# A change to a kernel

A Trainium2 kernel in Tile for eight cores. Each change is traced through the code before it is run; then its result is given, and at the end why.

## The inputs

From the reference program:

~~~python
kernel_name = 'mk_xattn_ffn_d1_seqx_r8_9f8753'
~~~

The reference program's inputs, by name, type and shape, before any split over the cores:

~~~text
x: bfloat16 [8, 256, 128]
ctx_512: bfloat16 [8, 1601, 64]
L0_xattn_Wq: bfloat16 [128, 128]
L0_xattn_bq: bfloat16 [128]
L0_xattn_Wk: bfloat16 [64, 128]
L0_xattn_bk: bfloat16 [128]
L0_xattn_Wv: bfloat16 [64, 128]
L0_xattn_bv: bfloat16 [128]
L0_ffn_norm_weight: bfloat16 [128]
L0_ffn_router_w: bfloat16 [8, 128]
L0_ffn_sw1: bfloat16 [128, 512]
L0_ffn_sb1: bfloat16 [512]
L0_ffn_sw2: bfloat16 [512, 128]
L0_ffn_sb2: bfloat16 [128]
L0_ffn_ew1: bfloat16 [8, 128, 512]
L0_ffn_eb1: bfloat16 [8, 512]
L0_ffn_ew2: bfloat16 [8, 512, 128]
L0_ffn_eb2: bfloat16 [8, 128]
~~~

## The kernel

This version passes the check below.

~~~python
import concourse.bass as bass
from concourse import mybir
from concourse.libnrt import (
    PhysicalAddress,
    get_dma_mask_from_physical,
    logical_to_physical_core_id,
)
BF = mybir.dt.bfloat16
F32 = mybir.dt.float32
ALU = mybir.AluOpType
ACT = mybir.ActivationFunctionType
X = mybir.AxisListType.X
LK = 1601
NT = 13
LAST = LK - 12 * 128
def input_shard_spec():
    ax = ("core_a", "core_b", "hbm")
    return {"x": (ax, None, None), "ctx_512": (ax, None, None)}
def kernel(tc, ins, outs):
    nc = tc.nc
    pe, act, dve, pool_e, sp = nc.tensor, nc.scalar, nc.vector, nc.gpsimd, nc.sync
    ins = {k: v[tuple(slice(None) for _ in v.shape)] for k, v in ins.items()}
    out = outs[0][:, :, :]
    x, ctx = ins["x"], ins["ctx_512"]
    ET = mybir.EngineType
    def row(name):
        return ins[name].rearrange("(o f) -> o f", o=1)
    with (
        nc.allow_non_contiguous_dma(reason="small vectors"),
        tc.sbuf_pool(name="sb", bufs=1) as sb,
        tc.sbuf_pool(name="rot", bufs=4) as rot,
        tc.psum_pool(name="psA", bufs=4) as psA,
        tc.psum_pool(name="psB", bufs=3) as psB,
        tc.psum_pool(name="psC", bufs=1) as psC,
        tc.manual_schedule(engines={ET.PE, ET.Activation, ET.DVE, ET.Pool}),
    ):
        x_sb = sb.tile([128, 2, 128], BF, name="x_sb")
        ctx_sb = sb.tile([128, NT + 1, 64], BF, name="ctx_sb")
        wq = sb.tile([128, 128], BF, name="wq")
        wk = sb.tile([128, 128], BF, name="wk")
        bq = sb.tile([128, 1], BF, name="bq")
        wvb = sb.tile([65, 129], BF, name="wvb")
        vec = sb.tile([128, 128], BF, name="vec")
        cb2 = sb.tile([128, 128], BF, name="cb2")
        b1r = sb.tile([128, 512], BF, name="b1r")
        w1s = [sb.tile([128, n, 512], BF, name=f"w1_{k}") for k, n in enumerate((1, 2, 2, 2, 2))]
        w2s = [sb.tile([128, n, 4, 128], BF, name=f"w2_{k}") for k, n in enumerate((1, 2, 2, 2, 2))]
        def load_experts(g):
            if g == 0:
                sp.dma_start(out=w1s[0][:, 0, :], in_=ins["L0_ffn_sw1"])
                sp.dma_start(
                    out=w2s[0][:, 0, :, :], in_=ins["L0_ffn_sw2"].rearrange("(p b) o -> p b o", b=4)
                )
            else:
                es = slice(2 * g - 2, 2 * g)
                sp.dma_start(out=w1s[g][:], in_=ins["L0_ffn_ew1"][es].rearrange("e d h -> d e h"))
                sp.dma_start(
                    out=w2s[g][:], in_=ins["L0_ffn_ew2"][es].rearrange("e (p b) o -> p e b o", b=4)
                )
        warm = sb.tile([128, 512], BF, name="warm")
        dve.memset(warm[:], 0.0)
        dve.memset(wk[64:128, :], 0.0)
        dve.memset(vec[:], 0.0)
        dve.memset(cb2[:], 0.0)
        act.preload_act_table_set("natural_log_exp_and_others")
        sp.dma_start(out=x_sb[:], in_=x[0].rearrange("(p i) d -> p i d", i=2))
        pool_e.dma_start(out=wq[:], in_=ins["L0_xattn_Wq"])
        pool_e.memset(ctx_sb[0:LAST, 13, :], 0.0)
        sp.dma_start(out=wk[0:64, :], in_=ins["L0_xattn_Wk"])
        sp.dma_start(
            out=ctx_sb[:, 0:12, :], in_=ctx[0, 0:1536, :].rearrange("(p j) d -> p j d", j=12)
        )
        pool_e.memset(b1r[:], 0.0)
        sp.dma_start(out=bq[:], in_=ins["L0_xattn_bq"].rearrange("(p f) -> p f", f=1))
        sp.dma_start(out=ctx_sb[0:LAST, 12, :], in_=ctx[0, 1536:LK, :])
        sp.dma_start(out=wvb[0:64, 0:128], in_=ins["L0_xattn_Wv"])
        sp.dma_start(out=wvb[64:65, 0:128], in_=row("L0_xattn_bv"))
        sp.dma_start(out=vec[0:8, :], in_=ins["L0_ffn_router_w"])
        sp.dma_start(out=vec[8:9, :], in_=row("L0_ffn_norm_weight"))
        sp.dma_start(out=b1r[0:8, :], in_=ins["L0_ffn_eb1"])
        sp.dma_start(out=b1r[8:9, :], in_=row("L0_ffn_sb1"))
        load_experts(1)
        load_experts(2)
        sp.dma_start(out=cb2[0:8, :], in_=ins["L0_ffn_eb2"])
        sp.dma_start(out=cb2[8:9, :], in_=row("L0_ffn_sb2"))
        load_experts(3)
        load_experts(4)
        load_experts(0)
        ident = sb.tile([128, 128], BF, name="ident")
        identf = sb.tile([128, 128], F32, name="identf")
        ctxT = sb.tile([65, NT * 128], BF, name="ctxT")
        ctx65 = sb.tile([128, NT, 65], BF, name="ctx65")
        cbarT = sb.tile([65, 2, 128], F32, name="cbarT")
        wvf = sb.tile([65, 129], F32, name="wvf")
        eps = sb.tile([128, 1], F32, name="eps")
        eps2 = sb.tile([128, 1], F32, name="eps2")
        every = sb.tile([128, 8, 256], BF, name="every")
        comb = sb.tile([128, 2, 128], F32, name="comb")
        corr = sb.tile([128, 128], F32, name="corr")
        r8 = sb.tile([128, 2, 8], F32, name="r8")
        pool_e.memset(ident[:], 0.0)
        pool_e.affine_select(
            out=ident[:], in_=ident[:], compare_op=ALU.not_equal, fill=1.0, base=0,
            pattern=[[-1, 128]], channel_multiplier=1,
        )
        act.activation(ctxT[64:65, :], warm[64:65, 0:1].to_broadcast([1, NT * 128]), ACT.Exp)
        dve.memset(eps[:], 1e-5)
        dve.memset(eps2[:], 1e-13)
        dve.memset(wvb[0:64, 128:129], 0.0)
        dve.memset(wvb[64:65, 128:129], 1.0)
        pool_e.memset(ctx65[:, :, 64:65], 1.0)
        pool_e.tensor_copy(ctx65[:, 0:4, 0:64], ctx_sb[:, 0:4, :])
        pool_e.tensor_copy(ctx65[:, 4:8, 0:64], ctx_sb[:, 4:8, :])
        pool_e.tensor_copy(ctx65[:, 8:12, 0:64], ctx_sb[:, 8:12, :])
        pool_e.tensor_copy(ctx65[0:LAST, 12, 0:64], ctx_sb[0:LAST, 12, :])
        pool_e.tensor_copy(wvf[:], wvb[:])
        pool_e.tensor_copy(identf[:], ident[:])
        pool_e.memset(comb[:], 0.0)
        pool_e.memset(comb[:, :, 8:9], 1.0)
        pool_e.memset(corr[:], 0.0)
        pool_e.memset(every[:], 0.0)
        pool_e.memset(r8[:], -1.0)
        def warm_up(*widths):
            wp = psC.tile([128, 512], F32, name="wp", tag="c")
            for w in widths:
                pe.matmul(wp[:, 0:w], lhsT=warm[:, 0:128], rhs=warm[:, 0:w], start=True, stop=True)
        warm_up(512, 512, 512, 512, 512, 128)
        st = sb.tile([128, 2, 6], F32, name="st")
        mv = sb.tile([128, 2, 2], F32, name="mv")
        rstd = sb.tile([128, 2], F32, name="rstd")
        xn = sb.tile([128, 2, 128], BF, name="xn")
        xnT = sb.tile([128, 256], BF, name="xnT")
        qs = sb.tile([128, 256], BF, name="qs")
        m_sb = sb.tile([128, 128], BF, name="m_sb")
        bqk = sb.tile([128, 1], F32, name="bqk")
        wqkT = sb.tile([128, 256], BF, name="wqkT")
        def ctx_t(a, b, tp=None, o=0):
            tp = tp or psA.tile([128, 1024], BF, name="tp", tag="a")
            for j in range(a, b):
                n = LAST if j == 12 else 128
                pe.transpose(
                    tp[:, (o + j - a) * 128 : (o + j - a) * 128 + n],
                    ctx_sb[0:n, j : j + 2, :].rearrange("p j d -> p (j d)"), ident[0:n, 0:n],
                )
            return tp
        def ctx_copy(tp, a, b):
            w = min(LK, b * 128) - a * 128
            dve.tensor_copy(ctxT[0:64, a * 128 : a * 128 + w], tp[0:64, 0:w])
        def ln1(i):
            dve.bn_stats(out=st[:, i, :], in_=x_sb[:, i, :])
            dve.bn_aggr(out=mv[:, i, :], in_=st[:, i, :])
            act.activation(rstd[:, i : i + 1], mv[:, i, 1:2], ACT.Ln, bias=eps[:])
            act.activation(rstd[:, i : i + 1], rstd[:, i : i + 1], ACT.Exp, scale=-0.5)
        def ln1_apply(i):
            dve.tensor_scalar(
                xn[:, i, :], x_sb[:, i, :], mv[:, i, 0:1], rstd[:, i : i + 1],
                op0=ALU.subtract, op1=ALU.mult,
            )
        def query_t(i):
            xp = psC.tile([128, 128], BF, name="xp", tag="c")
            pe.transpose(xp[:], xn[:, i, :], ident[:])
            return xp
        def query_copy(i, xp):
            dve.tensor_copy(xnT[:, i * 128 : (i + 1) * 128], xp[:])
        def query(i):
            qp = psC.tile([128, 128], F32, name="qp", tag="c")
            pe.matmul(
                qp[:], lhsT=m_sb[:], rhs=xnT[:, i * 128 : (i + 1) * 128], start=True, stop=True
            )
            return qp
        ln1(0)
        wp1 = psB.tile([128, 256], BF, name="wp1", tag="b")
        pe.transpose(wp1[:, 0:128], wq[:], ident[:])
        pe.transpose(wp1[:, 128:256], wk[:], ident[:])
        act.copy(wqkT[:], wp1[:])
        ln1(1)
        ln1_apply(0)
        warm_up(256)
        tp0 = ctx_t(0, 2)
        xp = query_t(0)
        mp = psB.tile([128, 129], F32, name="mp", tag="b")
        pe.matmul(mp[:, 0:128], lhsT=wqkT[:, 0:128], rhs=wqkT[:, 128:256], start=True, stop=True)
        pe.matmul(mp[:, 128:129], lhsT=wqkT[:, 128:256], rhs=bq[:], start=True, stop=True)
        ctx_t(2, 4, tp0, 2)
        query_copy(0, xp)
        act.copy(m_sb[:], mp[:, 0:128])
        act.copy(bqk[:], mp[:, 128:129])
        ln1_apply(1)
        ctx_copy(tp0, 0, 4)
        tp1 = ctx_t(4, 6)
        qp = query(0)
        act.activation(qs[:, 0:128], qp[:], ACT.Identity, bias=bqk[:])
        ctx_t(6, 8, tp1, 2)
        ctx_copy(tp1, 4, 8)
        pT = sb.tile([128, 2, NT, 128], BF, name="pT")
        groups = ((0, 4), (4, 8), (8, 12), (12, 13))
        def exps(i, g):
            a, b = groups[g]
            n0 = LAST if a == 12 else 128
            sp_ = psB.tile([128, 512], F32, name="sp_", tag="b")
            for j in range(a, b):
                n = LAST if j == 12 else 128
                pe.matmul(
                    sp_[0:n, (j - a) * 128 : (j - a + 1) * 128],
                    lhsT=ctxT[:, j * 128 : j * 128 + n], rhs=qs[0:65, i * 128 : (i + 1) * 128],
                    start=True, stop=True,
                )
            act.activation(
                pT[0:n0, i, a:b, :],
                sp_[0:n0, 0 : 128 * (b - a)].rearrange("p (j q) -> p j q", q=128), ACT.Exp,
            )
        cbs, ovs = {}, {}
        def pv(i, g):
            a, b = groups[g]
            if g == 0:
                cbs[i] = psA.tile([65, 128], F32, name="cb", tag="a")
            for j in range(a, b):
                n = LAST if j == 12 else 128
                pe.matmul(
                    cbs[i][:], lhsT=ctx65[0:n, j, :], rhs=pT[0:n, i, j, :],
                    start=(j == 0), stop=(j == 12),
                )
        def attn(i):
            dve.tensor_copy(cbarT[:, i, :], cbs[i][:])
            ovs[i] = psA.tile([128, 129], F32, name="ov", tag="a")
            pe.matmul(ovs[i][:], lhsT=cbarT[:, i, :], rhs=wvf[:], start=True, stop=True)
        x2 = sb.tile([128, 2, 128], F32, name="x2")
        rs = sb.tile([128, 2], F32, name="rs")
        xn2 = sb.tile([128, 2, 128], F32, name="xn2")
        st2 = sb.tile([128, 2, 6], F32, name="st2")
        mv2 = sb.tile([128, 2, 2], F32, name="mv2")
        rstd2 = sb.tile([128, 2], F32, name="rstd2")
        vT = sb.tile([128, 9], F32, name="vT")
        hT = sb.tile([128, 256], BF, name="hT")
        hTf = sb.tile([128, 256], F32, name="hTf")
        def residual(i):
            dve.reciprocal(rs[:, i : i + 1], ovs[i][:, 128:129])
            residual2(i)
        def residual2(i):
            dve.scalar_tensor_tensor(
                x2[:, i, :], ovs[i][:, 0:128], rs[:, i : i + 1], x_sb[:, i, :],
                op0=ALU.mult, op1=ALU.add,
            )
        def stats2(i):
            dve.bn_stats(out=st2[:, i, :], in_=x2[:, i, :])
            dve.bn_aggr(out=mv2[:, i, :], in_=st2[:, i, :])
        def norm_act(i):
            act.activation(
                rstd2[:, i : i + 1], mv2[:, i, 1:2], ACT.Ln, bias=eps2[:], scale=1.0 + 1e-8
            )
            act.activation(rstd2[:, i : i + 1], rstd2[:, i : i + 1], ACT.Exp, scale=-0.5)
        def norm_dve(i):
            dve.tensor_scalar(
                xn2[:, i, :], x2[:, i, :], mv2[:, i, 0:1], rstd2[:, i : i + 1],
                op0=ALU.subtract, op1=ALU.mult,
            )
        def normed(i):
            qsl = slice(i * 128, (i + 1) * 128)
            hp = psB.tile([128, 128], F32, name="hp", tag="b")
            pe.transpose(hp[:], xn2[:, i, :], identf[:])
            act.activation(hT[:, qsl], hp[:], ACT.Copy, scale=vT[:, 8:9])
            yield
            act.activation(hTf[:, qsl], hp[:], ACT.Copy, scale=vT[:, 8:9])
            yield
        pr = sb.tile([128, 2, 8], F32, name="pr")
        t8 = sb.tile([128, 2, 8], F32, name="t8")
        pm = sb.tile([128, 2, 8], F32, name="pm")
        den = sb.tile([128, 2], F32, name="den")
        cT = sb.tile([128, 256], BF, name="cT")
        def router(i):
            lg = psC.tile([128, 8], F32, name="lg", tag="c")
            pe.matmul(
                lg[:], lhsT=hTf[:, i * 128 : (i + 1) * 128], rhs=vT[:, 0:8], start=True, stop=True
            )
            yield
            act.activation(pr[:, i, :], lg[:], ACT.Exp, scale=-1.0)
            yield
            dve.tensor_scalar(pr[:, i, :], pr[:, i, :], 1.0, None, op0=ALU.add)
            yield
            dve.reciprocal(pr[:, i, :], pr[:, i, :])
            yield
            dve.max(out=t8[:, i, :], in_=pr[:, i, :])
            yield
            dve.tensor_copy(r8[:, i, 0:2], t8[:, i, 0:2])
            dve.scalar_tensor_tensor(
                den[:, i : i + 1], t8[:, i, 0:1], 1e-6, t8[:, i, 1:2], op0=ALU.add, op1=ALU.add
            )
            yield
            dve.match_replace(
                out=pm[:, i, :], in_to_replace=r8[:, i, :], in_values=pr[:, i, :], imm_value=-2.0
            )
            dve.reciprocal(den[:, i : i + 1], den[:, i : i + 1])
            yield
            dve.scalar_tensor_tensor(
                comb[:, i, 0:8], pm[:, i, :], 0.0, pr[:, i, :], op0=ALU.is_lt, op1=ALU.mult
            )
            yield
            dve.tensor_scalar(
                comb[:, i, 0:8], comb[:, i, 0:8], den[:, i : i + 1], None, op0=ALU.mult
            )
            yield
        def comb_t(i):
            cp = psC.tile([128, 128], F32, name="cp", tag="c")
            pe.transpose(cp[:], comb[:, i, :], identf[:])
            act.copy(cT[:, i * 128 : (i + 1) * 128], cp[:])
        b1f = sb.tile([128, 4, 9], F32, name="b1f")
        b1h = sb.tile([128, 4, 9], BF, name="b1h")
        nb1 = sb.tile([128, 4, 9], F32, name="nb1")
        acc = sb.tile([128, 2, 128], F32, name="acc")
        mine = sb.tile([128, 2, 128], BF, name="mine")
        def weights(e):
            k, s = (0, 0) if e == 8 else (e // 2 + 1, e % 2)
            return w1s[k][:, s, :].rearrange("d (p b) -> d b p", b=4), w2s[k][:, s, :, :]
        def pair_weights(e):
            w1e, w2e = w1s[e // 2 + 1], w2s[e // 2 + 1]
            return w1e[:].rearrange("d s (p b) -> d s b p", b=4), w2e[:]
        def act_blocks(e):
            return 1 if e in (0, 1) else 3 if e in (4, 5, 8) else 2
        class Pair:
            def __init__(self, e):
                self.e = e
                self.hps, self.hs, self.eo = {}, {}, None
            def up(self, i):
                w1e, _ = pair_weights(self.e)
                self.hps[i] = [
                    psA.tile([128, 2, 2, 128], F32, name="hps", tag="a") for _ in range(2)
                ]
                for s in range(2):
                    for b in range(4):
                        pe.matmul(
                            self.hps[i][b // 2][:, s, b % 2, :], lhsT=w1e[:, s, b, :],
                            rhs=hT[:, i * 128 : (i + 1) * 128], start=True, stop=True,
                        )
            def relu(self, i):
                e, na = self.e, act_blocks(self.e)
                self.hs[i] = rot.tile([128, 4, 2, 128], BF, name="hs", tag="hs")
                for s in range(2):
                    for b in range(na):
                        act.activation(
                            self.hs[i][:, b, s, :], self.hps[i][0][:, s, b, :], ACT.Relu,
                            bias=b1f[:, b, e + s : e + s + 1],
                        )
                for h, lo, hi in ((1, 2, 4), (0, na, 2)):
                    if lo < hi:
                        dve.tensor_tensor(
                            self.hs[i][:, lo:hi, :, :].rearrange("p b s q -> p s b q"),
                            self.hps[i][h][:, :, lo - 2 * h : hi - 2 * h, :],
                            nb1[:, lo:hi, e : e + 2].rearrange("p b s -> p s b").unsqueeze(3)
                            .to_broadcast([128, 2, hi - lo, 128]),
                            op=ALU.max,
                        )
            def down(self, i):
                _, w2e = pair_weights(self.e)
                if self.eo is None:
                    self.eo = psB.tile([128, 2, 2, 128], F32, name="eo", tag="b")
                for s in range(2):
                    for b in range(4):
                        pe.matmul(
                            self.eo[:, s, i, :], lhsT=self.hs[i][:, b, s, :], rhs=w2e[:, s, b, :],
                            start=(b == 0), stop=(b == 3),
                        )
            def combine(self):
                e = self.e
                part = rot.tile([128, 2, 2, 128], F32, name="part2", tag="part2")
                dve.tensor_tensor(
                    part[:], self.eo[:],
                    comb[:, :, e : e + 2].rearrange("p i s -> p s i").unsqueeze(3)
                    .to_broadcast([128, 2, 2, 128]),
                    op=ALU.mult,
                )
                for s in range(2):
                    pool_e.tensor_tensor(
                        acc[:], (x2 if e + s == 0 else acc)[:], part[:, s, :, :], op=ALU.add
                    )
        class Job:
            def __init__(self, e):
                self.e = e
                self.na = act_blocks(e)
            def up(self):
                w1e, _ = weights(self.e)
                self.hs = rot.tile([128, 4, 256], BF, name="hs", tag="hs")
                self.hps = [psA.tile([128, 2, 256], F32, name="hps", tag="a") for _ in range(2)]
                for b in range(4):
                    pe.matmul(
                        self.hps[b // 2][:, b % 2, :], lhsT=w1e[:, b, :], rhs=hT[:],
                        start=True, stop=True,
                    )
            def relu(self):
                na = self.na
                for h, lo, hi in ((1, max(na, 2), 4), (0, na, 2)):
                    if lo < hi:
                        dve.tensor_tensor(
                            self.hs[:, lo:hi, :], self.hps[h][:, lo - 2 * h : hi - 2 * h, :],
                            nb1[:, lo:hi, self.e : self.e + 1].to_broadcast([128, hi - lo, 256]),
                            op=ALU.max,
                        )
                for b in range(na):
                    act.activation(
                        self.hs[:, b, :], self.hps[b // 2][:, b % 2, :], ACT.Relu,
                        bias=b1f[:, b, self.e : self.e + 1],
                    )
            def down(self):
                _, w2e = weights(self.e)
                self.eo = psB.tile([128, 2, 128], F32, name="eo", tag="b")
                for i in range(2):
                    for b in range(4):
                        pe.matmul(
                            self.eo[:, i, :], lhsT=self.hs[:, b, i * 128 : (i + 1) * 128],
                            rhs=w2e[:, b, :], start=(b == 0), stop=(b == 3 and self.e != 8),
                        )
                    if self.e == 8:
                        pe.matmul(
                            self.eo[:, i, :], lhsT=cT[:, i * 128 : (i + 1) * 128], rhs=cb2c[:],
                            start=False, stop=True,
                        )
            def combine(self, how="pool"):
                e = self.e
                if how == "add":
                    dve.tensor_tensor(acc[:], self.eo[:], acc[:], op=ALU.add)
                elif how == "pool":
                    part = rot.tile([128, 2, 128], F32, name="part", tag="part")
                    dve.tensor_tensor(
                        part[:], self.eo[:], comb[:, :, e : e + 1].to_broadcast([128, 2, 128]),
                        op=ALU.mult,
                    )
                    pool_e.tensor_tensor(
                        acc[:], (x2 if e == 0 else acc)[:], part[:], op=ALU.add
                    )
                else:
                    for i in range(2):
                        dve.scalar_tensor_tensor(
                            (mine if how == "out" else acc)[:, i, :], self.eo[:, i, :],
                            comb[:, i, e : e + 1], acc[:, i, :], op0=ALU.mult, op1=ALU.add,
                        )
        cb2c = sb.tile([128, 128], BF, name="cb2c")
        def fix_biases():
            cp = psC.tile([128, 9], F32, name="cp", tag="c")
            for e in range(9):
                _, w2e = weights(e)
                for b in range(act_blocks(e), 4):
                    pe.matmul(
                        cp[:, e : e + 1], lhsT=w2e[:, b, :], rhs=b1h[:, b, e : e + 1],
                        start=(b == act_blocks(e)), stop=(b == 3),
                    )
            act.copy(corr[:, 0:9], cp[:])
            yield
            cq = psC.tile([128, 128], F32, name="cq", tag="c")
            pe.transpose(cq[:], corr[:], identf[:])
            dve.tensor_tensor(cb2c[:], cq[:], cb2[:], op=ALU.add)
        def load_vectors():
            vtp = psC.tile([128, 128], BF, name="vtp", tag="c")
            pe.transpose(vtp[:], vec[:], ident[:])
            dve.tensor_copy(vT[:], vtp[:, 0:9])
        def load_biases():
            btp = psC.tile([128, 4, 128], BF, name="btp", tag="c")
            b1v = b1r[:].rearrange("e (p b) -> e b p", b=4)
            for b in range(4):
                pe.transpose(btp[:, b, :], b1v[:, b, :], ident[:])
            dve.tensor_copy(b1f[:], btp[:, :, 0:9])
            pool_e.tensor_copy(b1h[:], b1f[:])
            pool_e.tensor_scalar(nb1[:], b1f[:], -1.0, None, op0=ALU.mult)
        gate = tc.collective(replica_groups=[list(range(8))], shared_outs=[every[:]], sems=1)
        cc = gate.__enter__()
        good = sb.tile([128, 2], F32, name="good")
        total = sb.tile([1, 2], F32, name="total")
        bad = sb.tile([1, 1], mybir.dt.int32, name="bad")
        onesf = sb.tile([128, 128], F32, name="onesf")
        pool_e.memset(onesf[:], 1.0)
        def count_bad():
            dve.tensor_scalar(good[:], rs[:], 1e-30, 1e30, op0=ALU.max, op1=ALU.min)
            dve.tensor_tensor(good[:], good[:], rs[:], op=ALU.is_equal)
            yield
            gp = psC.tile([128, 2], F32, name="gp", tag="c")
            pe.matmul(gp[:], lhsT=onesf[:], rhs=good[:], start=True, stop=True)
            yield
            act.copy(total[:], gp[0:1, :])
            pool_e.tensor_tensor(total[:, 0:1], total[:, 0:1], total[:, 1:2], op=ALU.add)
            pool_e.tensor_scalar(bad[:], total[:, 0:1], -1.0, 256.0, op0=ALU.mult, op1=ALU.add)
        def drain(gen, n=99):
            for _ in range(n):
                if next(gen, 0) == 0:
                    return
        exps(0, 0)
        xp = query_t(1)
        query_copy(1, xp)
        tp2 = ctx_t(8, 13)
        exps(0, 1)
        ctx_copy(tp2, 8, 13)
        qp = query(1)
        dve.tensor_scalar(qs[:, 128:256], qp[:], bqk[:], None, op0=ALU.add)
        exps(0, 2)
        pv(0, 0)
        exps(0, 3)
        load_vectors()
        pv(0, 1)
        exps(1, 0)
        load_biases()
        exps(1, 1)
        pv(0, 2)
        pv(0, 3)
        attn(0)
        exps(1, 2)
        residual(0)
        stats2(0)
        pv(1, 0)
        exps(1, 3)
        norm_act(0)
        pv(1, 1)
        pv(1, 2)
        pv(1, 3)
        attn(1)
        dve.reciprocal(rs[:, 1:2], ovs[1][:, 128:129])
        norm_dve(0)
        residual2(1)
        stats2(1)
        warm_up(512, 512)
        h0, h1 = normed(0), normed(1)
        r0, r1, cb, fix = router(0), router(1), count_bad(), fix_biases()
        pa, pb = Pair(0), Pair(2)
        jobs = [Job(e) for e in (4, 5, 6, 8, 7)]
        next(h0)
        norm_act(1)
        pa.up(0)
        next(h0)
        norm_dve(1)
        next(r0)
        pb.up(0)
        pa.relu(0)
        next(h1)
        next(r0)
        pb.relu(0)
        pa.down(0)
        pa.up(1)
        next(h1)
        drain(r0, 3)
        pa.relu(1)
        next(r1)
        pb.down(0)
        pb.up(1)
        next(r1)
        drain(r0, 3)
        pb.relu(1)
        pa.down(1)
        jobs[0].up()
        for _ in range(8):
            drain(r0, 1)
            drain(r1, 1)
        jobs[0].relu()
        pa.combine()
        next(cb)
        pb.down(1)
        jobs[1].up()
        comb_t(0)
        jobs[1].relu()
        jobs[0].down()
        pb.combine()
        jobs[2].up()
        comb_t(1)
        jobs[2].relu()
        jobs[0].combine()
        jobs[1].down()
        next(fix)
        jobs[3].up()
        drain(cb, 1)
        jobs[1].combine()
        jobs[3].relu()
        jobs[2].down()
        drain(fix, 1)
        jobs[4].up()
        drain(cb, 1)
        jobs[4].relu()
        jobs[2].combine()
        jobs[3].down()
        n_bad = nc.values_load(
            bad[:], engines=[ET.PE, ET.Activation, ET.DVE, ET.Pool], min_val=0, max_val=256,
            skip_runtime_bounds_check_because="a count of 256 rows",
        )
        jobs[4].down()
        jobs[3].combine("add")
        jobs[4].combine("out")
        with tc.If(n_bad > 0, preferred_fallthrough_block=False):
            cm = sb.tile([128, 4], F32, name="cm")
            nm = sb.tile([128, 1], BF, name="nm")
            for i in range(2):
                qsl = slice(i * 128, (i + 1) * 128)
                for c in range(4):
                    w = min(512, LK - c * 512)
                    sc = psA.tile([128, 512], F32, name="sc", tag="a")
                    pe.matmul(
                        sc[:, 0:w], lhsT=qs[0:64, qsl], rhs=ctxT[0:64, c * 512 : c * 512 + w],
                        start=True, stop=True,
                    )
                    dve.tensor_reduce(cm[:, c : c + 1], sc[:, 0:w], axis=X, op=ALU.max)
                dve.tensor_reduce(nm[:], cm[:], axis=X, op=ALU.max, negate=True)
                np_ = psB.tile([65, 128], F32, name="np_", tag="b")
                pe.matmul(np_[64:65, :], lhsT=nm[:], rhs=ident[:], start=True, stop=True)
                act.copy(qs[64:65, qsl], np_[64:65, :])
            for i in range(2):
                for g in range(4):
                    exps(i, g)
                    pv(i, g)
                attn(i)
                residual(i)
                stats2(i)
                norm_act(i)
                norm_dve(i)
                drain(normed(i))
                for _ in router(i):
                    pass
                comb_t(i)
            for e in (0, 1, 2, 3, 4, 5, 6, 8, 7):
                job = Job(e)
                job.up()
                job.relu()
                job.down()
                job.combine("pool" if e == 0 else "add" if e == 8 else "out" if e == 7 else "stt")
        ov_out = out.flatten().rearrange("(r p f) -> p r f", r=8, p=128)
        mine_f = mine[:].rearrange("p i f -> p (i f)")
        if True:
            for arm in tc.SwitchCoreId([mybir.EngineType.Pool]):
                rank = arm.logical % 8
                if rank == 0:
                    cc.wait_entry_barrier(synchronizes=[every[:]])
                    inc = 0
                    for r in range(1, 8):
                        src = logical_to_physical_core_id(arm.logical + r, arm.node_id_4)
                        inc += bin(get_dma_mask_from_physical(src, arm.pa.phys)).count("1")
                    cc.wait_inc(cc.sems[0], inc, acquire=[every[:]])
                else:
                    root = logical_to_physical_core_id(arm.logical - rank, arm.node_id_4)
                    pa = PhysicalAddress.from_phys(root, node_id=arm.node_id_4)
                    cc.remote_dma(
                        every[:, rank, :], mine_f, remote_sem=cc.sems[0], pid=pa.pnc,
                        routing_id=pa.rid,
                        dma_engine_mask=get_dma_mask_from_physical(arm.pa.phys, root),
                    )
        gate.__exit__(None, None, None)
        sp.dma_start(out=ov_out[:, 0, :], in_=mine_f)
        sp.dma_start(out=ov_out[:, 1:8, :], in_=every[:, 1:8, :])
~~~

## The check

Each version is built for the chip and then run in the instruction-level simulator with its race detector on. The run must end, and the outputs must be finite and agree with the reference within bounds. A version can fail by a data race, a semaphore race, a deadlock, NaN or inf, wrong values, a read of memory that it has not written, or a refusal by the build. The simulator fills memory that was never written with NaN and refuses most reads of bytes that still belong to an earlier tile. Tile gives a tile its slot at its first write; tiles of one tag take their slots in the order in which the code first writes them, while other ready work may be reordered; a deadlock over slots is found when the kernel is built.

## Change 1, to the kernel above

~~~diff
--- before.py
+++ after.py
@@ -39,7 +39,8 @@
         wq = sb.tile([128, 128], BF, name="wq")
         wk = sb.tile([128, 128], BF, name="wk")
         bq = sb.tile([128, 1], BF, name="bq")
-        wvb = sb.tile([65, 129], BF, name="wvb")
+        wvb = sb.tile([128, 128], BF, name="wvb")
+        bvb = sb.tile([128, 128], BF, name="bvb")
         vec = sb.tile([128, 128], BF, name="vec")
         cb2 = sb.tile([128, 128], BF, name="cb2")
         b1r = sb.tile([128, 512], BF, name="b1r")
@@ -61,11 +62,12 @@
         dve.memset(warm[:], 0.0)
         dve.memset(wk[64:128, :], 0.0)
         dve.memset(vec[:], 0.0)
+        dve.memset(wvb[64:128, :], 0.0)
         dve.memset(cb2[:], 0.0)
         act.preload_act_table_set("natural_log_exp_and_others")
         sp.dma_start(out=x_sb[:], in_=x[0].rearrange("(p i) d -> p i d", i=2))
         pool_e.dma_start(out=wq[:], in_=ins["L0_xattn_Wq"])
-        pool_e.memset(ctx_sb[0:LAST, 13, :], 0.0)
+        pool_e.memset(ctx_sb[:, 12:14, :], 0.0)
         sp.dma_start(out=wk[0:64, :], in_=ins["L0_xattn_Wk"])
         sp.dma_start(
             out=ctx_sb[:, 0:12, :], in_=ctx[0, 0:1536, :].rearrange("(p j) d -> p j d", j=12)
@@ -73,8 +75,8 @@
         pool_e.memset(b1r[:], 0.0)
         sp.dma_start(out=bq[:], in_=ins["L0_xattn_bq"].rearrange("(p f) -> p f", f=1))
         sp.dma_start(out=ctx_sb[0:LAST, 12, :], in_=ctx[0, 1536:LK, :])
-        sp.dma_start(out=wvb[0:64, 0:128], in_=ins["L0_xattn_Wv"])
-        sp.dma_start(out=wvb[64:65, 0:128], in_=row("L0_xattn_bv"))
+        sp.dma_start(out=wvb[0:64, :], in_=ins["L0_xattn_Wv"])
+        sp.dma_start(out=bvb[:], in_=row("L0_xattn_bv").to_broadcast([128, 128]))
         sp.dma_start(out=vec[0:8, :], in_=ins["L0_ffn_router_w"])
         sp.dma_start(out=vec[8:9, :], in_=row("L0_ffn_norm_weight"))
         sp.dma_start(out=b1r[0:8, :], in_=ins["L0_ffn_eb1"])
@@ -89,9 +91,9 @@
         ident = sb.tile([128, 128], BF, name="ident")
         identf = sb.tile([128, 128], F32, name="identf")
         ctxT = sb.tile([65, NT * 128], BF, name="ctxT")
-        ctx65 = sb.tile([128, NT, 65], BF, name="ctx65")
-        cbarT = sb.tile([65, 2, 128], F32, name="cbarT")
-        wvf = sb.tile([65, 129], F32, name="wvf")
+        cbarT = sb.tile([128, 2, 128], BF, name="cbarT")
+        xb = sb.tile([128, 2, 128], F32, name="xb")
+        ones = sb.tile([128, 1], BF, name="ones")
         eps = sb.tile([128, 1], F32, name="eps")
         eps2 = sb.tile([128, 1], F32, name="eps2")
         every = sb.tile([128, 8, 256], BF, name="every")
@@ -103,17 +105,12 @@
             out=ident[:], in_=ident[:], compare_op=ALU.not_equal, fill=1.0, base=0,
             pattern=[[-1, 128]], channel_multiplier=1,
         )
-        act.activation(ctxT[64:65, :], warm[64:65, 0:1].to_broadcast([1, NT * 128]), ACT.Exp)
+        pool_e.memset(ctxT[64:65, :], 1.0)
         dve.memset(eps[:], 1e-5)
         dve.memset(eps2[:], 1e-13)
-        dve.memset(wvb[0:64, 128:129], 0.0)
-        dve.memset(wvb[64:65, 128:129], 1.0)
-        pool_e.memset(ctx65[:, :, 64:65], 1.0)
-        pool_e.tensor_copy(ctx65[:, 0:4, 0:64], ctx_sb[:, 0:4, :])
-        pool_e.tensor_copy(ctx65[:, 4:8, 0:64], ctx_sb[:, 4:8, :])
-        pool_e.tensor_copy(ctx65[:, 8:12, 0:64], ctx_sb[:, 8:12, :])
-        pool_e.tensor_copy(ctx65[0:LAST, 12, 0:64], ctx_sb[0:LAST, 12, :])
-        pool_e.tensor_copy(wvf[:], wvb[:])
+        dve.memset(ones[:], 1.0)
+        for i in range(2):
+            pool_e.tensor_tensor(xb[:, i, :], x_sb[:, i, :], bvb[:], op=ALU.add)
         pool_e.tensor_copy(identf[:], ident[:])
         pool_e.memset(comb[:], 0.0)
         pool_e.memset(comb[:, :, 8:9], 1.0)
@@ -192,6 +189,7 @@
         act.activation(qs[:, 0:128], qp[:], ACT.Identity, bias=bqk[:])
         ctx_t(6, 8, tp1, 2)
         ctx_copy(tp1, 4, 8)
+        tp2 = ctx_t(8, 11)
         pT = sb.tile([128, 2, NT, 128], BF, name="pT")
         groups = ((0, 4), (4, 8), (8, 12), (12, 13))
         def exps(i, g):
@@ -209,23 +207,27 @@
                 pT[0:n0, i, a:b, :],
                 sp_[0:n0, 0 : 128 * (b - a)].rearrange("p (j q) -> p j q", q=128), ACT.Exp,
             )
-        cbs, ovs = {}, {}
+        rs = sb.tile([128, 2], F32, name="rs")
+        cbs, sums, ovs = {}, {}, {}
         def pv(i, g):
             a, b = groups[g]
             if g == 0:
-                cbs[i] = psA.tile([65, 128], F32, name="cb", tag="a")
+                cbs[i] = psA.tile([128, 128], F32, name="cb", tag="a")
+                sums[i] = psA.tile([128, 1], F32, name="sum", tag="a")
             for j in range(a, b):
                 n = LAST if j == 12 else 128
+                flags = dict(start=(j == 0), stop=(j == 12))
+                pe.matmul(sums[i][:], lhsT=pT[0:n, i, j, :], rhs=ones[0:n, :], **flags)
                 pe.matmul(
-                    cbs[i][:], lhsT=ctx65[0:n, j, :], rhs=pT[0:n, i, j, :],
-                    start=(j == 0), stop=(j == 12),
+                    cbs[i][:], lhsT=ctx_sb[0:n, j : j + 2, :].rearrange("p j d -> p (j d)"),
+                    rhs=pT[0:n, i, j, :], **flags,
                 )
         def attn(i):
             dve.tensor_copy(cbarT[:, i, :], cbs[i][:])
-            ovs[i] = psA.tile([128, 129], F32, name="ov", tag="a")
-            pe.matmul(ovs[i][:], lhsT=cbarT[:, i, :], rhs=wvf[:], start=True, stop=True)
+            dve.reciprocal(rs[:, i : i + 1], sums[i][:])
+            ovs[i] = psA.tile([128, 128], F32, name="ov", tag="a")
+            pe.matmul(ovs[i][:], lhsT=cbarT[:, i, :], rhs=wvb[:], start=True, stop=True)
         x2 = sb.tile([128, 2, 128], F32, name="x2")
-        rs = sb.tile([128, 2], F32, name="rs")
         xn2 = sb.tile([128, 2, 128], F32, name="xn2")
         st2 = sb.tile([128, 2, 6], F32, name="st2")
         mv2 = sb.tile([128, 2, 2], F32, name="mv2")
@@ -234,11 +236,8 @@
         hT = sb.tile([128, 256], BF, name="hT")
         hTf = sb.tile([128, 256], F32, name="hTf")
         def residual(i):
-            dve.reciprocal(rs[:, i : i + 1], ovs[i][:, 128:129])
-            residual2(i)
-        def residual2(i):
             dve.scalar_tensor_tensor(
-                x2[:, i, :], ovs[i][:, 0:128], rs[:, i : i + 1], x_sb[:, i, :],
+                x2[:, i, :], ovs[i][:], rs[:, i : i + 1], xb[:, i, :],
                 op0=ALU.mult, op1=ALU.add,
             )
         def stats2(i):
@@ -481,25 +480,25 @@
                 if next(gen, 0) == 0:
                     return
         exps(0, 0)
+        ctx_t(11, 13, tp2, 3)
+        ctx_copy(tp2, 8, 13)
         xp = query_t(1)
         query_copy(1, xp)
-        tp2 = ctx_t(8, 13)
         exps(0, 1)
-        ctx_copy(tp2, 8, 13)
         qp = query(1)
         dve.tensor_scalar(qs[:, 128:256], qp[:], bqk[:], None, op0=ALU.add)
         exps(0, 2)
+        load_vectors()
         pv(0, 0)
         exps(0, 3)
-        load_vectors()
+        exps(1, 0)
         pv(0, 1)
-        exps(1, 0)
-        load_biases()
         exps(1, 1)
         pv(0, 2)
         pv(0, 3)
+        exps(1, 2)
+        load_biases()
         attn(0)
-        exps(1, 2)
         residual(0)
         stats2(0)
         pv(1, 0)
@@ -509,9 +508,8 @@
         pv(1, 2)
         pv(1, 3)
         attn(1)
-        dve.reciprocal(rs[:, 1:2], ovs[1][:, 128:129])
         norm_dve(0)
-        residual2(1)
+        residual(1)
         stats2(1)
         warm_up(512, 512)
         h0, h1 = normed(0), normed(1)
~~~

### Trace

1. Hunks in order.
 - `wvb` becomes [128,128] BF, and a new `bvb` [128,128] BF appears.
 - `wvb[64:128]` gets a DVE memset to 0.
 - The Pool memset on `ctx_sb` widens to `[:, 12:14, :]`.
 - The Wv DMA fills `wvb[0:64, :]`; the bv DMA becomes a broadcast into `bvb`.
 - `ctx65` and `wvf` are dropped. `cbarT` becomes [128,2,128] BF; `xb` (F32) and `ones` (BF) are added.
 - Row 64 of `ctxT` comes from a Pool memset.
 - `tp2` is split into `ctx_t(8, 11)` and `ctx_t(11, 13, tp2, 3)`.
 - `rs` is declared earlier, and `sums` tiles join tag "a". `pv`, `attn` and `residual` are rewritten, and `residual2` goes.
 - `load_vectors`, `load_biases` and some `exps` calls move.

2. Unwritten bytes in `ctx_sb`. `pv` now reads `ctx_sb[0:n, j : j + 2, :]` with LAST = 1601 − 1536 = 65.
 - j=0 reads chunks 0–1, and j=10 reads 10–11, all from the 12-chunk DMA.
 - j=11 reads chunks 11–12 on 128 partitions. Rows 65–127 of chunk 12 hold zeros from the widened memset.
 - j=12 reads chunks 12–13 on 65 rows, and chunk 13 is zero.
 - The chunk 12 DMA is traced after the memset over the same bytes, so Tile orders that write-after-write. No unwritten byte is read.

3. Does the extra half of the product matter? For j, rows 64–127 of `cb` hold chunk j+1 weighted by p of chunk j, which is meaningless but finite. `attn` multiplies by `wvb`, whose rows 64–127 are zero from `dve.memset(wvb[64:128, :], 0.0)`, and finite times zero adds nothing. The Wv DMA covers rows 0–63, so all of `wvb` is written.

4. Operand shapes.
 - `sums`: lhsT `pT[0:n, i, j, :]` is K=n, M=128; rhs `ones[0:n, :]` is K=n, N=1; output is [128,1].
 - `cb`: lhsT is K=n, M=128; rhs N=128; output is [128,128] F32, 512 bytes per partition.
 - `ov`: lhsT and rhs both have K=128 and are both BF.
 - For j=12, `pT` is read on rows 0–64, exactly those that `exps` writes with n0 = 65.
 - `ones` is written by `dve.memset(ones[:], 1.0)` before use.

5. Do the two interleaved accumulation groups clear each other? Per the Trainium skill's PSUM page, a first matmul clears the written-bits of its whole 2 KiB bank over the quadrants it touches. `sums[i]` and `cbs[i]` are separate tiles, each padded to one bank, so they lie in different banks. With start at j=0 and stop at j=12, each group opens once.

6. Slots of tag "a", four banks, in first-write order.
 - tp0, tp1 and tp2 take three. `sum` 0 is written before `cb` 0 and takes the fourth.
 - `cb` 0 needs tp0 free; its last reader `ctx_copy(tp0, 0, 4)` is long past on DVE.
 - `ov` 0 takes what tp1 leaves, and `sum` 1 what tp2 leaves after `ctx_copy(tp2, 8, 13)`.
 - `cb` 1 takes the bank of `sum` 0 or `cb` 0, both last read in `attn(0)`.
 - `ov` 1 takes another freed bank.
 - The `hps` of `pa.up(0)` and `pb.up(0)` need four banks. `sum` 1 and `cb` 1 end in `attn(1)`, and `ov` 1 ends at `residual(1)`, which precedes both calls on DVE and needs only PE work already issued.
 - No cycle appears. The fallback follows the same pattern of three tiles per i after the `sc` tiles.

7. Tag "c", one bank. The new sequence is xp(1), qp(1), vtp, btp, `wp`. Each predecessor has a DVE copy or `tensor_scalar` as last reader, traced before the next PE write, except qp(0), read by the ACT `qs` activation that precedes `exps(0, 0)`. On DVE, `ctx_copy(tp2, 8, 13)` now precedes `query_copy(1, xp)`; it waits for PE transposes issued before `query_t(1)`. No wait points backward.

8. Tag "b", three banks. `wp1` and `mp` end in ACT copies, and each `sp_` ends in its own ACT Exp. `exps(1, 0)` needs `qs[:, 128:256]`, written by DVE from qp(1), whose producer is already issued. The extra `exps` placed ahead of `pv` only wait for earlier Exp calls.

9. The split `tp2`. The first call fills columns 0–383. The second has o=3: j=11 goes to 384–511 and j=12 to 512–576. `ctx_copy` reads w = 1601 − 1024 = 577 columns. The odd count 65 zeroes the half-word after column 576, which lies inside the 1024-wide tile and is never read.

10. Removed Exp on `ctxT` row 64. It gave exp(0) = 1, and the Pool memset gives 1.0 too. It sits before the `xb` adds in Pool order, so the late bv DMA does not hold it. The table preload remains. `ctx_copy` writes rows 0–63 only, so rows are disjoint.

11. Pool adds `xb` from `x_sb` and `bvb`, both SBUF, so the ban on PSUM for Pool is respected. `row("L0_xattn_bv").to_broadcast([128, 128])` is a DRAM source with a repeated row; the DMA page allows repeated sources. Rows are 128 contiguous elements, with no cast. Pool then waits for this DMA before `identf`, `comb` and `every`; that DMA waits on no Pool result beyond the early memsets, so nothing circles.

12. Algebra. Formerly (Σp·ctx·Wv + Σp·bv)/Σp + x; now (Σp·ctx·Wv)·`rs` + (x + bv). These are equal. `scalar_tensor_tensor` has one PSUM tensor, `ovs[i][:]`, while `rs` and `xb` are in SBUF. `rs` still serves `count_bad`: an infinite sum gives 0, which fails the 1e-30 test.

13. Rounding. `cbarT` and its weights go from F32 to BF. Wv was already BF, so only `cbarT` is newly rounded, about 0.4% relative at most per entry, averaged over 64 terms. `pT` and `qs` already carry BF rounding of the same order. Could a router near-tie flip under it? Possibly, but the attention part averages 1601 rows and is likely small beside x. The printed lines do not give the bounds.

14. Leftover names: `ctx65`, `wvf` and `residual2` have no remaining uses. `rs` is declared before `attn`, and `tp2` before its second use.

15. Weighing: no race, cycle, unwritten read or illegal operand was found. The riskiest new access is `pv` reading two chunks at j=11 and 12; `pool_e.memset(ctx_sb[:, 12:14, :], 0.0)` together with the zeroed `wvb` rows closes it. The residual risk is the BF rounding of `cbarT`, ahead of wrong values through routing. The forecast is a pass.

Verdict before the run: it passes the check (chance of passing: 80 in 100).

### Result

The version passed the check.

## Why change 1 passed

A near version read memory that it had not written, or went out of bounds:

~~~text
concourse.bass_interp.WorkerFailure: Worker process crashed during simulation: 1 (exit code 1), 2 (exit code 1), 3 (exit code 1), 4 (exit code 1), 5 (exit code 1), 6 (exit code 1), 7 (exit code 1), 8 (exit code 1)
Worker 1 raised RuntimeError: Attempt to read data for sbuf tensor ctx_sb_112 (id: 7) accessed memory that's partially uninitialized
(The other workers' errors are in this exception's `raised`, and on stderr.)
~~~

From that version to this one:

~~~diff
--- before.py
+++ after.py
@@ -68,5 +68,5 @@
         sp.dma_start(out=x_sb[:], in_=x[0].rearrange("(p i) d -> p i d", i=2))
         pool_e.dma_start(out=wq[:], in_=ins["L0_xattn_Wq"])
-        pool_e.memset(ctx_sb[0:LAST, 13, :], 0.0)
+        pool_e.memset(ctx_sb[:, 12:14, :], 0.0)
         sp.dma_start(out=wk[0:64, :], in_=ins["L0_xattn_Wk"])
         sp.dma_start(
~~~

The easiest place to break is `lhsT=ctx_sb[0:n, j : j + 2, :]` in `pv`. With LAST = 1601 − 1536 = 65, the chunk 12 DMA fills only rows 0–64. At j = 11, n is 128, so the matmul also reads rows 65–127 of chunk 12, which `pool_e.memset(ctx_sb[:, 12:14, :], 0.0)` writes.

The near version differs only there: it cleared `ctx_sb[0:LAST, 13, :]`, leaving those 63 rows unwritten, and its message says `ctx_sb` was read "partially uninitialized". The message names no instruction. Only the j = 11 transpose and the j = 11 matmul in `pv` read those rows, and the kernel before the change passes with the same transpose, so the matmul is the reader that is left. The rule, that unwritten bytes may as a rule not be read, comes from the check and that message.

In the kernel before the change, `pv` read `ctx65`, which took chunk 12 on `0:LAST` alone. Its transpose at j = 11 did span the unwritten rows, yet that kernel passes; why the simulator accepts this is not printed.

Zeroed bytes also keep the borrowed half finite, and `dve.memset(wvb[64:128, :], 0.0)` then cancels it.

On a chip. No chip run of this version is shown, and a pass in the simulator leaves that open.

The trace in hindsight. The forecast was right. Step 2 decided it: it found rows 65–127 of chunk 12 read at j = 11 and named the memset that covers them; step 3 showed why the extra half adds nothing. Recounts agree: 577 columns in step 9, three "a" tiles per i in step 6, 0.4% as the largest bf16 rounding in step 13. The trace did not mention that the j = 11 transpose also spans those rows. Step 13 rested on a guess, that the attention part is small beside x, with the bounds not printed; the pass settles that doubt for the checked inputs. The fallback branch after the change is not shown to have run.

To carry over. When a matmul reads a wider slice of a loaded buffer in place of a packed copy, list the rows of a partly filled last chunk that the neighbouring index now covers, and find the write that fills them and the zero that cancels them.
